# Selective state-space layer followed by a block-quantised gated feed-forward layer

A Trainium2 kernel in raw Bass, and a series of changes to it. Each change is traced through the code, then its result is given.

The 4096 input rows are handled as 8 tiles of 512, and each engine but sync runs its own program through `run`: two opening steps, a loop over the middle steps and two closing steps. Step t does the norm, input projection, convolution and decay scans of tile t, the chunked state-space output of tile t - 1, and the feed-forward layer of tile t - 2. Buffers such as `xf`, `xr`, `u` and `gz` come in pairs chosen by tile parity, while the PSUM banks and the quantisation buffers `qsrc`, `qnrm`, `qsum` and `qout` are shared by all tiles. Every `Event` is a semaphore that only counts up, and a wait asks for the absolute count `item * self.per + n`. The operands of the feed-forward matmuls are rounded in blocks of 16 by adding each scaled value to a large base, which has a floor, and taking the sum from that base again.

## The inputs

The reference program's inputs, by name, type and shape:

~~~text
L0_attn_x: float32 [4, 1024, 256]
L0_attn_W_in: float32 [1024, 256]
L0_attn_conv_w: float32 [512, 1, 4]
L0_attn_conv_b: float32 [512]
L0_attn_W_x: float32 [32, 512]
L0_attn_W_dt: float32 [16, 512]
L0_attn_b_dt: float32 [16]
L0_attn_A_log: float32 [16]
L0_attn_D: float32 [512]
L0_attn_W_out: float32 [256, 512]
L0_ffn_w_gate: float32 [704, 256]
L0_ffn_w_up: float32 [704, 256]
L0_ffn_w_down: float32 [256, 704]
~~~

## The kernel

This version passes the check below. Parts that the changes do not touch are left out, as marked.

~~~python
from contextlib import ExitStack
import concourse.bass as bass
import concourse.mybir as mybir
import numpy as np
F32 = mybir.dt.float32
ACT = mybir.ActivationFunctionType
ALU = mybir.AluOpType
AX = mybir.AxisListType
P = 128
BATCH, SEQ, DM = 4, 1024, 256
DI = 512
NS = 16
TAPS = 4
FF = 704
BLK = 16
EPS = 1e-5
TILE = 512
NT = BATCH * SEQ // TILE
NC = TILE // P
KD = DM // P
ME = DI // P
SUB = 16
NSUB = P // SUB
FK = (FF + P - 1) // P
FLAST = FF - (FK - 1) * P
FPAD = FK * P
GW = [256, 256, FF - 512]
NG = len(GW)
QX = NC * DM
XB, HB = QX // BLK, FF // BLK
BCROWS = 80
BIG = float(2 ** 22)
LOW = 1.5 * BIG
TIE = 1.0 + 2.0 ** -22
CONSTS = {}
_at = 0
for _name, _n in (("ident", P), ("k_mask", P), ("q_mask", P), ("d_mask", P), ("g_lo", P), ("g_hi", P),
                  ("block", P), ("sel_lo", SUB), ("sel_hi", SUB), ("state_sel", NS), ("k_one", TILE), ("q_one", TILE)):
    CONSTS[_name] = (_at, _at + _n)
    _at += _n
NCONST = _at
PARAMS = {}
_at = 0
for _name, _n in (("conv_w", ME * TAPS), ("conv_b", ME), ("D", ME), ("A_log", 1), ("b_dt", 1)):
    PARAMS[_name] = (_at, _at + _n)
    _at += _n
NPARAM = _at
CONV_DONE = [2 * TAPS * (m // 2) + 2 * (TAPS - 1) + m % 2 + 1 for m in range(ME)]
class Event:
    def __init__(self, nc, ctx, name, per):
        self.sem = ctx.enter_context(nc.semaphore(name))
        self.per = per
    def at(self, item, n):
        return item * self.per + n
def wait(engine, event, item, n):
    value = event.at(item, n)
    if not isinstance(value, int) or value > 0:
        engine.wait_ge(event.sem, value)
def build(nc, x, w_in_t, w_bc_t, w_out_t, w_gu, w_down, params, consts, out):
    x_v = x.rearrange("(t c p) d -> t p c d", c=NC, p=P)
    out_v = out.rearrange("(t c p) d -> t p c d", c=NC, p=P)
    ctx = ExitStack()
    with ctx:
        def sb(name, shape, dt=F32):
            return ctx.enter_context(nc.sbuf_tensor(name, shape, dt))
        def bank(name):
            return ctx.enter_context(nc.psum_tensor(name, [P, 512], F32))
        def event(name, per):
            return Event(nc, ctx, name, per)
        cst = sb("cst", [P, NCONST])
        prm = sb("prm", [P, NPARAM])
        carrier = sb("carrier", [P, 1])
        neg_a = sb("neg_a", [P, 1])
        win_t = sb("win_t", [P, KD, 2 * DI])
        wbc_t = sb("wbc_t", [P, ME, BCROWS])
        wout_t = sb("wout_t", [P, ME, DM])
        wgu_t = sb("wgu_t", [P, KD, NG, 512])
        wd_t = sb("wd_t", [P, FK, DM])
        def const(name):
            return cst[:, CONSTS[name][0]:CONSTS[name][1]]
        def param(name):
            return prm[:, PARAMS[name][0]:PARAMS[name][1]]
        ident = const("ident")
        xf = [sb(f"xf{j}", [P, NC, DM]) for j in range(2)]
        xr = [sb(f"xr{j}", [P, NC, DM]) for j in range(2)]
        xn_t = sb("xn_t", [P, KD, TILE])
        xi = sb("xi", [P, ME, TAPS - 1 + TILE])
        u = [sb(f"u{j}", [P, ME, TILE]) for j in range(2)]
        gz = [sb(f"gz{j}", [P, ME, TILE]) for j in range(2)]
# ... lines 90 to 103 left out
        q0s = sb("q0s", [NS, TILE])
        ones = sb("ones", [NS, P])
        kk = [sb(f"kk{j}", [P, TILE]) for j in range(2)]
        z_lo = [sb(f"z_lo{j}", [P, TILE]) for j in range(2)]
# ... lines 108 to 121 left out
        QSH = {"x": XB, "h": HB}
        qsrc = {q: sb(f"{q}q_src", [P, n, BLK]) for q, n in QSH.items()}
        qnrm = {q: sb(f"{q}q_nrm", [P, n, BLK]) for q, n in QSH.items()}
        qabs = {q: sb(f"{q}q_abs", [P, n, BLK]) for q, n in QSH.items()}
        qsum = {q: sb(f"{q}q_sum", [P, n, BLK]) for q, n in QSH.items()}
        qmax = {q: sb(f"{q}q_max", [P, n]) for q, n in QSH.items()}
        qneg = {q: sb(f"{q}q_neg", [P, n]) for q, n in QSH.items()}
# ... lines 129 to 136 left out
        ffn_b = [bank("ffn0"), bank("ffn1")]
        consts_in = event("consts_in", 16)
        wproj_in = event("wproj_in", 16)
        wx_in = event("wx_in", 16)
# ... lines 141 to 154 left out
        proj_read = event("proj_read", 2 * ME + 1)
        conv = event("conv", ME * TAPS + 1)
        u_ready = event("u_ready", ME)
        soft_act = event("soft_act", 4)
# ... lines 159 to 162 left out
        scans = event("scans", 5)
        factors = event("factors", 6)
        ut_ps = event("ut_ps", NC)
        ut_ready = event("ut_ready", NC)
# ... lines 167 to 178 left out
        q_max = {q: event(f"{q}q_max_e", 1) for q in "xh"}
        q_scale = {q: event(f"{q}q_scale_e", 3) for q in "xh"}
        q_norm = {q: event(f"{q}q_norm_e", 1) for q in "xh"}
        q_abs = {q: event(f"{q}q_abs_e", 1) for q in "xh"}
        q_round = {q: event(f"{q}q_round_e", 2) for q in "xh"}
        q_done = {q: event(f"{q}q_done_e", 1) for q in "xh"}
        WX, WH = 3, 2
        w_ps = event("w_ps", 1)
        w_ready = event("w_ready", 1)
        xq_ps = event("xq_ps", KD)
        xq_ready = event("xq_ready", KD)
        gu_ps = event("gu_ps", NG * NC)
        sg_ready = event("sg_ready", NG * NC)
        h_mul = event("h_mul", NG * NC)
        hq_ps = event("hq_ps", 2 * NC)
        hq_ready = event("hq_ready", 3 * NC)
        down_ps = event("down_ps", NC)
        out_ready = event("out_ready", NC)
        w_gu_v = [w_gu[i].rearrange("p (b k) -> p b k", k=BLK) for i in range(WX)]
        w_down_v = [w_down[i].rearrange("p (b k) -> p b k", k=BLK) for i in range(WH)]
        block = ctx.enter_context(nc.Block())
        def run(engine, step):
            step(0, 0, True, False, False)
            step(0, 1, True, True, False)
            with engine.Fori(1, NT // 2) as p:
                step(p, 0, True, True, True)
                step(p, 1, True, True, True)
            step(NT // 2, 0, False, True, True)
            step(NT // 2, 1, False, False, True)
        @block.sync
        def _(sp):
            sp.dma_start(cst[:], consts).then_inc(consts_in.sem, 16)
            sp.dma_start(xf[0][:], x_v[0]).then_inc(xf_in[0].sem, 16)
            sp.dma_start(prm[:], params).then_inc(consts_in.sem, 16)
            sp.dma_start(win_t[:], w_in_t).then_inc(wproj_in.sem, 16)
            sp.dma_start(wbc_t[:], w_bc_t).then_inc(wproj_in.sem, 16)
# ... lines 215 to 217 left out
            def weights():
                for i in range(1, WX):
                    if i < WH:
                        wait(sp, q_norm["h"], i, 0)
                        sp.dma_start(qsrc["h"][:], w_down_v[i]).then_inc(wh_in.sem, 16)
                    wait(sp, w_ready, 4 * i - 2, 0)
                    sp.dma_start(qsrc["x"][:], w_gu_v[i]).then_inc(wx_in.sem, 16)
            def step(p, j, front, back, ffn, follows=True):
# ... lines 226 to 229 left out
                for c in range(NC):
                    if ffn:
                        wait(sp, out_ready, t - 2, c + 1)
                        sp.dma_start(out_v[t - 2][:, c, :], xr[j][:, c, :]).then_inc(out_sent[c].sem, 16)
                    if front:
# ... lines 235 to 237 left out
                    if c == 2 and front:
                        wait(sp, proj_read, t, 6)
                        wait(sp, factors, t - 1, 6)
                        wait(sp, masked, t - 1, 6)
                        for r in range(3):
# ... lines 243 to 259 left out
        def _(pe):
            pe.wait_ge(consts_in.sem, 32)
            def transpose_x(t, j, t0_free, t1_free):
                for k, free in ((0, t0_free), (1, t1_free)):
                    if k == 0:
                        wait(pe, normed[0], t, 1)
                    if free:
                        wait(pe, *free)
                    for c in range(NC):
                        last = pe.transpose(tr_b[k][:, c * P:(c + 1) * P], xf[j][:, c, k * P:(k + 1) * P], ident)
                    last.then_inc(xn_ps.sem, 1)
            def project(t, j, m, pos):
                b = proj_b[(pos + j) % 2]
                if pos == 0:
                    wait(pe, xn_ready, t, KD)
                wait(pe, proj_read, t, pos - 1)
                for k in range(KD):
                    last = pe.matmul(b[:], win_t[:, k, m * P:(m + 1) * P], xn_t[:, k, :],
                                     start=k == 0, stop=k == KD - 1)
                last.then_inc(proj_ps.sem, 1)
            def project_bc(t, j, pos):
                b = proj_b[(pos + j) % 2]
                wait(pe, proj_read, t, pos - 1)
                for m in range(ME):
                    wait(pe, u_ready, t, m + 1)
                    last = pe.matmul(b[0:BCROWS, :], wbc_t[:, m, :], u[j][:, m, :],
                                     start=m == 0, stop=m == ME - 1)
                last.then_inc(proj_ps.sem, 1)
            def chunk_transpose(t, j, c, free):
                wait(pe, *free)
                for m in range(ME):
                    last = pe.transpose(tr_b[0][:, m * P:(m + 1) * P], u[j][:, m, c * P:(c + 1) * P], ident)
                last.then_inc(ut_ps.sem, 1)
            def chunk_m(t, j, c, free):
                s = slice(c * P, (c + 1) * P)
                wait(pe, factors, t, 6)
                wait(pe, *free)
                pe.matmul(tr_b[1][:, 0:P + NS], kk[j][:, s], qq[j][:, c, :], start=True, stop=True)
                pe.matmul(tr_b[1][:, P + NS:P + NS + SUB], z_lo[j][:, s], const("sel_lo"), start=True, stop=False)
                pe.matmul(tr_b[1][:, P + NS:P + NS + SUB], z_hi[j][:, s], const("sel_hi"),
                          start=False, stop=True).then_inc(m_ps.sem, 1)
# ... lines 301 to 316 left out
            def chunk_state(t, c, free):
                wait(pe, *free)
                wait(pe, hs_ready, t, 2 * c + 2)
                for m in range(ME):
                    last = pe.transpose(tr_b[0][0:NS, m * P:(m + 1) * P], hs_t[:, m, :], ident)
                last.then_inc(hs_ps.sem, 1)
            def chunk_out(t, c, free):
                wait(pe, *free)
                wait(pe, yg_ready, t, c + 1)
                for m in range(ME):
                    last = pe.matmul(tr_b[1][:, 0:DM], yg[:, m, :], wout_t[:, m, :], start=m == 0, stop=m == ME - 1)
                last.then_inc(o_ps.sem, 1)
            def transpose_xq(t, t0_free, t1_free):
                src = qout["x"][:].rearrange("p b k -> p (b k)")
                for k, free in ((0, t0_free), (1, t1_free)):
                    if k == 0:
                        wait(pe, q_done["x"], t + WX, 1)
                    wait(pe, *free)
                    for c in range(NC):
                        last = pe.transpose(tr_b[k][:, c * P:(c + 1) * P],
                                            src[:, c * DM + k * P:c * DM + (k + 1) * P], ident)
                    last.then_inc(xq_ps.sem, 1)
            def gate_up(t, c):
                for g in range(NG):
                    if g == 0:
                        wait(pe, xq_ready, t, KD)
                        wait(pe, hq_ready, t, 3 * c)
                    elif g == 1:
                        wait(pe, out_ready, t, c)
                    else:
                        wait(pe, h_mul, t, NG * c + 1)
                    for k in range(KD):
                        last = pe.matmul(ffn_b[g % 2][:, 0:2 * GW[g]], xq_t[:, k, c * P:(c + 1) * P],
                                         wgu_t[:, k, g, 0:2 * GW[g]], start=k == 0, stop=k == KD - 1)
                    last.then_inc(gu_ps.sem, 1)
            def hq_transposes(done, bank_a_free, bank_b_free, done_a, done_b):
                src = qout["h"][:].rearrange("p b k -> p (b k)")
                wait(pe, *done)
                wait(pe, *bank_a_free)
                for k in range(4):
                    last = pe.transpose(ffn_b[1][:, k * P:(k + 1) * P], src[:, k * P:(k + 1) * P], ident)
                last.then_inc(done_a, 1)
                wait(pe, *bank_b_free)
                pe.transpose(ffn_b[0][:, 0:P], src[:, 4 * P:5 * P], ident)
                pe.transpose(ffn_b[0][0:FLAST, P:2 * P], src[:, 5 * P:FF], ident).then_inc(done_b, 1)
            def down(t, c):
                hq_transposes((q_done["h"], WH + NC * t + c, 1), (h_mul, t, NG * c + 2), (h_mul, t, NG * c + 3),
                              hq_ps.sem, hq_ps.sem)
                wait(pe, hq_ready, t, 3 * c + 3)
                for k in range(FK):
                    n = P if k < FK - 1 else FLAST
                    last = pe.matmul(ffn_b[1][:, 0:DM], hq_t[0:n, k, :], wd_t[0:n, k, :],
                                     start=k == 0, stop=k == FK - 1)
                last.then_inc(down_ps.sem, 1)
            def weights():
                n = 0
                src = qout["x"][:].rearrange("p b k -> p (b k)")
                for i in range(WX):
                    wait(pe, q_done["x"], i, 1)
                    for half in range(2):
                        wait(pe, w_ready, n, 0)
                        for r in range(2):
                            for k in range(KD):
                                col = (2 * half + r) * DM + k * P
                                last = pe.transpose(ffn_b[n % 2][:, (KD * r + k) * P:(KD * r + k + 1) * P],
                                                    src[:, col:col + P], ident)
                        last.then_inc(w_ps.sem, 1)
                        n += 1
                    if i < WH:
                        hq_transposes((q_done["h"], i, 1), (w_ready, n, 0), (w_ready, n, 0), w_ps.sem, w_ps.sem)
                        n += 2
# ... lines 388 to 437 left out
        def _(act):
            def ln_root(n, t):
                wait(act, stats[n], t, 2)
                wait(act, newton[n], t, 0)
                act.activation(lnt[n][:, 0, :], lnm[n][:, :, 1], ACT.Ln, bias=EPS).then_inc(lnexp[n].sem, 1)
                wait(act, lnexp[n], t, 1)
                act.activation(lnt[n][:, 1, :], lnt[n][:, 0, :], ACT.Exp, scale=-0.5).then_inc(lnexp[n].sem, 1)
            def x_transposed(t):
                for k in range(KD):
                    wait(act, xn_ps, t, k + 1)
                    act.activation(xn_t[:, k, :], tr_b[k][:], ACT.Copy).then_inc(xn_ready.sem, 1)
            def read_xi(t, j, m):
                wait(act, proj_ps, t, m + 1)
                wait(act, conv, t, 0)
                act.activation(xi[:, m, TAPS - 1:], proj_b[(m + j) % 2][:], ACT.Copy).then_inc(proj_read.sem, 1)
            def read_z(t, j, m, pos):
                wait(act, proj_ps, t, pos + 1)
                wait(act, yg_ready, t - 2, NC)
                act.activation(gz[j][:, m - ME, :], proj_b[(pos + j) % 2][:], ACT.Silu).then_inc(proj_read.sem, 1)
            def read_bc(t, j, pos):
                wait(act, proj_ps, t, pos + 1)
                wait(act, rep_in, t, 0)
                act.activation(bcs[:], proj_b[(pos + j) % 2][0:BCROWS, :], ACT.Identity,
                               bias=param("b_dt")[0:BCROWS, :]).then_inc(proj_read.sem, 1)
            def silu_u(t, j, m):
                wait(act, conv, t, CONV_DONE[m])
                act.activation(u[j][:, m, :], u[j][:, m, :], ACT.Silu).then_inc(u_ready.sem, 1)
            def softplus(t):
# ... lines 466 to 476 left out
            def decay(t):
                wait(act, soft_dve, t, 3)
                wait(act, masked, t, 0)
                wait(act, scans, t, 0)
                act.activation(da[:, 0:TILE], expo[:], ACT.Exp, scale=neg_a[:, 0:1]).then_inc(da_ready.sem, 1)
            def chunk_copies(t, c):
                wait(act, ut_ps, t, c + 1)
                wait(act, y_ps, t, 2 * c)
                act.activation(u_t[:], tr_b[0][:], ACT.Copy).then_inc(ut_ready.sem, 1)
                wait(act, m_ps, t, c + 1)
                act.activation(m_t[:], tr_b[1][:, 0:P + NS], ACT.Copy).then_inc(m_base.sem, 1)
            def chunk_state(t, c):
                wait(act, hs_ps, t, c)
                for b in range(2):
                    wait(act, y_ps, t, 2 * c + b + 1)
                    src = y_b[b][:, 0:2 * (P + NS)].rearrange("p (m n) -> p m n", m=2)[:, :, P:P + NS]
                    act.activation(hs_t[:, 2 * b:2 * b + 2, :], src, ACT.Copy).then_inc(hs_ready.sem, 1)
            def xq_transposed(t):
                for k in range(KD):
                    wait(act, xq_ps, t, k + 1)
                    act.activation(xq_t[:, k, :], tr_b[k][:], ACT.Copy).then_inc(xq_ready.sem, 1)
            def gates(t, c):
                for g in range(NG):
                    wait(act, gu_ps, t, NG * c + g + 1)
                    act.activation(sg[:, 256 * g:256 * g + GW[g]], ffn_b[g % 2][:, 0:GW[g]],
                                   ACT.Silu).then_inc(sg_ready.sem, 1)
            def magnitude(q, n):
                wait(act, q_norm[q], n, 1)
                wait(act, q_round[q], n, 0)
                act.activation(qabs[q][:], qnrm[q][:], ACT.Abs, scale=BIG).then_inc(q_abs[q].sem, 1)
            def hq_copies(dst, w, a, b, ready):
                wait(act, *a)
                act.activation(dst[:, 0:4, w:w + P], ffn_b[1][:].rearrange("p (k n) -> p k n", k=4),
                               ACT.Copy).then_inc(ready, 1)
                wait(act, *b)
                act.activation(dst[:, 4, w:w + P], ffn_b[0][:, 0:P], ACT.Copy).then_inc(ready, 1)
                act.activation(dst[0:FLAST, 5, w:w + P], ffn_b[0][0:FLAST, P:2 * P], ACT.Copy).then_inc(ready, 1)
            def hq_transposed(t, c):
                wait(act, down_ps, t, c)
                hq_copies(hq_t, 0, (hq_ps, t, 2 * c + 1), (hq_ps, t, 2 * c + 2), hq_ready.sem)
            def weights():
                n = ready = 0
                for i in range(WX):
                    magnitude("x", i)
                    if i < WH:
                        magnitude("h", i)
                    for half in range(2):
                        wait(act, w_ps, n + 1, 0)
                        for r in range(2):
                            row = 4 * i + 2 * half + r
                            up, row = divmod(row, FK)
                            g = row // 2
                            w = min(P, GW[g] - (row % 2) * P)
                            o = up * GW[g] + (row % 2) * P
                            src = ffn_b[n % 2][:, KD * r * P:KD * (r + 1) * P].rearrange("p (k n) -> p k n", k=KD)
                            last = act.activation(wgu_t[:, :, g, o:o + w], src[:, :, 0:w], ACT.Copy)
                        last.then_inc(w_ready.sem, 1)
                        n += 1
                    if i < WH:
                        wait(act, w_ps, n + 1, 0)
                        act.activation(wd_t[:, 0:4, i * P:(i + 1) * P],
                                       ffn_b[1][:].rearrange("p (k n) -> p k n", k=4), ACT.Copy).then_inc(w_ready.sem, 1)
                        wait(act, w_ps, n + 2, 0)
                        act.activation(wd_t[:, 4, i * P:(i + 1) * P], ffn_b[0][:, 0:P], ACT.Copy)
                        act.activation(wd_t[0:FLAST, 5, i * P:(i + 1) * P], ffn_b[0][0:FLAST, P:2 * P],
                                       ACT.Copy).then_inc(w_ready.sem, 1)
                        n += 2
# ... lines 544 to 578 left out
                            read_z(t, j, m, m + 1)
                    if ffn:
                        magnitude("h", WH + NC * g + c)
                if front or back:
                    act.preload_act_table_set("natural_log_exp_and_others")
                if front:
                    softplus(t)
                if back:
                    ln_root(1, b)
                if front:
                    decay(t)
                if back:
                    magnitude("x", WX + b)
                if ffn:
                    hq_transposed(g, NC - 1)
                if not ffn and not back:
                    weights()
            act.wait_ge(consts_in.sem, 32)
            act.preload_act_table_set("natural_log_exp_and_others")
            act.activation(neg_a[:], param("A_log"), ACT.Exp).then_inc(nega_set.sem, 1)
            act.wait_ge(nega_set.sem, 1)
            act.activation(neg_a[:], neg_a[:], ACT.Copy, scale=-1.0).then_inc(nega_set.sem, 1)
            act.wait_ge(nega_set.sem, 2)
            run(act, step)
        @block.vector
        def _(dve):
            def ln_stats(n, t, src):
                for c in range(NC):
                    last = dve.bn_stats(lns[n][:, c, :], src[:, c, :])
                last.then_inc(stats[n].sem, 1)
                wait(dve, stats[n], t, 1)
                dve.memset(carrier[:], 0.0)
                for c in range(NC):
                    last = dve.bn_aggr(lnm[n][:, c, :], lns[n][:, c, :])
                last.then_inc(stats[n].sem, 1)
            def ln_apply(n, t, src, dst):
                r = lnt[n][:, 1, :]
                a, b2 = lnt[n][:, 2, :], lnt[n][:, 3, :]
                wait(dve, lnexp[n], t, 2)
                dve.scalar_tensor_tensor(a, lnm[n][:, :, 1], EPS, r, ALU.add, ALU.mult).then_inc(newton[n].sem, 1)
                wait(dve, newton[n], t, 1)
                dve.tensor_tensor(b2, a, r, ALU.mult).then_inc(newton[n].sem, 1)
                wait(dve, newton[n], t, 2)
                dve.tensor_scalar(a, b2, -0.5, 1.5, ALU.mult, ALU.add).then_inc(newton[n].sem, 1)
                wait(dve, newton[n], t, 3)
                dve.tensor_tensor(b2, a, r, ALU.mult).then_inc(newton[n].sem, 1)
                wait(dve, newton[n], t, 4)
                for c in range(NC):
                    last = dve.tensor_scalar(dst[:, c, :], src[:, c, :], lnm[n][:, c, 0:1], lnt[n][:, 3, c:c + 1],
                                             ALU.subtract, ALU.mult)
                last.then_inc(normed[n].sem, 1)
            def convolve(t, j, pair):
                for i in range(TAPS):
                    for n, m in enumerate(pair):
                        k = TAPS - 1 - i
                        w = param("conv_w")[:, m * TAPS + k:m * TAPS + k + 1]
                        src = xi[:, m, k:k + TILE]
                        if i == 0:
                            wait(dve, proj_read, t, m + 1)
                            if m == 0:
                                wait(dve, ut_ps, t - 2, NC)
                                wait(dve, conv, t - 1, ME * TAPS + 1)
                            dve.tensor_scalar(u[j][:, m, :], src, w, param("conv_b")[:, m:m + 1],
                                              ALU.mult, ALU.add).then_inc(conv.sem, 1)
                        else:
                            wait(dve, conv, t, 2 * TAPS * (m // 2) + 2 * (i - 1) + n + 1)
                            dve.scalar_tensor_tensor(u[j][:, m, :], src, w, u[j][:, m, :],
                                                     ALU.mult, ALU.add).then_inc(conv.sem, 1)
            def history(t, j):
                hist = xi[:, :, 0:TAPS - 1]
                wait(dve, conv, t, ME * TAPS)
                if j == 0:
                    dve.tensor_copy(hist, xi[:, :, TILE:TILE + TAPS - 1]).then_inc(conv.sem, 1)
                else:
                    dve.memset(hist, 0.0).then_inc(conv.sem, 1)
            def delta(t):
                wait(dve, soft_act, t, 4)
                dve.scalar_tensor_tensor(onep[:], onep[:], 1.0, expo[:], ALU.subtract,
                                         ALU.subtract).then_inc(soft_dve.sem, 1)
                dve.scalar_tensor_tensor(lnw[:], rep[:, 0, :], 0.0, lnw[:], ALU.max, ALU.add).then_inc(soft_dve.sem, 1)
                wait(dve, soft_dve, t, 2)
                dve.tensor_tensor(expo[:], lnw[:], onep[:], ALU.subtract).then_inc(soft_dve.sem, 1)
                wait(dve, soft_dve, t, 3)
                wait(dve, factors, t, 0)
                dve.tensor_tensor(db[:], expo[:], rep[:, 1, :], ALU.mult).then_inc(db_ready.sem, 1)
            def decay_factors(t, j):
                rev = slice(None, None, -1)
                cc = rep[:, 2, :]
                wait(dve, da_ready, t, 1)
                wait(dve, factors, t, 0)
                wait(dve, y_ps, t - 2, 2 * NC)
                for c in range(NC):
                    last = dve.tensor_tensor_scan(q0s[:, c * P:(c + 1) * P], da[0:NS, c * P:(c + 1) * P], ones[:],
                                                  1.0, ALU.mult, ALU.mult)
                last.then_inc(scans.sem, 1)
                wait(dve, masked, t, 1)
                dve.tensor_tensor_scan(kk[j][:, rev], da_k[:, rev], const("k_one")[:, rev], 0.0,
                                       ALU.mult, ALU.add).then_inc(scans.sem, 1)
                wait(dve, masked, t, 2)
                dve.tensor_tensor_scan(qs[:], da_q[:], const("q_one"), 0.0, ALU.mult, ALU.add).then_inc(scans.sem, 1)
                wait(dve, masked, t, 5)
                dve.tensor_tensor_scan(z_lo[j][:, rev], da_d[:, rev], c_lo[:, rev], 0.0,
                                       ALU.mult, ALU.add).then_inc(scans.sem, 1)
                wait(dve, masked, t, 6)
                dve.tensor_tensor_scan(z_hi[j][:, rev], da_d[:, rev], c_hi[:, rev], 0.0,
                                       ALU.mult, ALU.add).then_inc(scans.sem, 1)
                wait(dve, scans, t, 1)
                dve.tensor_tensor(q0[j][:], q0s[:], cc[0:NS, :], ALU.mult).then_inc(factors.sem, 1)
                dve.tensor_copy(dend[j][:], q0s[:].rearrange("n (c p) -> n c p", p=P)[:, :, P - 1]).then_inc(factors.sem, 1)
                wait(dve, scans, t, 2)
                wait(dve, db_ready, t, 1)
                dve.tensor_tensor(kk[j][:], kk[j][:], db[:], ALU.mult).then_inc(factors.sem, 1)
                wait(dve, scans, t, 3)
                dve.tensor_tensor(qq[j][:, :, 0:P], qs[:].rearrange("n (c p) -> n c p", p=P),
                                  c_q[:].rearrange("n (c p) -> n c p", p=P), ALU.mult).then_inc(factors.sem, 1)
                wait(dve, scans, t, 4)
                dve.tensor_tensor(z_lo[j][:], z_lo[j][:], db[:], ALU.mult).then_inc(factors.sem, 1)
                wait(dve, scans, t, 5)
                dve.tensor_tensor(z_hi[j][:], z_hi[j][:], db[:], ALU.mult).then_inc(factors.sem, 1)
            def chunk_m(t, c):
                wait(dve, m_base, t, c + 1)
                within = tr_b[1][:, P + NS:P + NS + SUB].unsqueeze(1).broadcast_to([P, NSUB, SUB])
                dve.tensor_tensor(m_in[:].rearrange("p (i s) -> p i s", i=NSUB), within,
                                  const("block").rearrange("p (i s) -> p i s", i=NSUB), ALU.mult).then_inc(m_within.sem, 1)
                wait(dve, m_within, t, c + 1)
                dve.tensor_tensor(m_t[:, 0:P], m_t[:, 0:P], m_in[:], ALU.add).then_inc(m_ready.sem, 1)
            def chunk_y(t, j, c):
                wait(dve, hs_ready, t, 2 * c + 2)
                wait(dve, yg_ready, t, c)
                for m in range(ME):
                    o = (m % 2) * (P + NS)
                    last = dve.scalar_tensor_tensor(yd[:, m, :], u[j][:, m, c * P:(c + 1) * P], param("D")[:, m:m + 1],
                                                    y_b[m // 2][:, o:o + P], ALU.mult, ALU.add)
                last.then_inc(yd_ready.sem, 1)
            def chunk_state(t, j, c):
                wait(dve, hs_ps, t, c + 1)
                if j == 0 and c == 0:
                    dve.tensor_copy(h[:], tr_b[0][0:NS, :]).then_inc(h_ready.sem, 1)
                else:
                    wait(dve, h_ready, t, c)
                    dve.scalar_tensor_tensor(h[:], h[:], dend[j][:, c:c + 1], tr_b[0][0:NS, :],
                                             ALU.mult, ALU.add).then_inc(h_ready.sem, 1)
            def residual(t, j, c, item):
                wait(dve, o_ps, t, c + 1)
                wait(dve, xr_in[j][c], item, 16)
                dve.tensor_tensor(xr[j][:, c, :], xr[j][:, c, :], tr_b[1][:, 0:DM], ALU.add).then_inc(x1_ready.sem, 1)
            def scale(q, n):
                dve.tensor_reduce(qmax[q][:], qsrc[q][:], AX.X, ALU.max,
                                  apply_absolute_value=True).then_inc(q_max[q].sem, 1)
                wait(dve, q_max[q], n, 1)
                dve.tensor_scalar(qinv[q][:], qmax[q][:], TIE / 6.0, TIE * 1e-12, ALU.mult, ALU.max).then_inc(q_scale[q].sem, 1)
                wait(dve, q_done[q], n, 0)
                dve.tensor_scalar(qneg[q][:], qmax[q][:], -1.0 / 6.0, -1e-12, ALU.mult, ALU.min).then_inc(q_scale[q].sem, 1)
                wait(dve, q_scale[q], n, 1)
                dve.reciprocal(qinv[q][:], qinv[q][:]).then_inc(q_scale[q].sem, 1)
            def rounding(q, n):
                wait(dve, q_abs[q], n, 1)
                wait(dve, q_done[q], n, 0)
                dve.scalar_tensor_tensor(qsum[q][:], qabs[q][:], LOW, qnrm[q][:], ALU.max,
                                         ALU.add).then_inc(q_round[q].sem, 1)
                wait(dve, q_round[q], n, 1)
                dve.scalar_tensor_tensor(qsum[q][:], qabs[q][:], LOW, qsum[q][:], ALU.max,
                                         ALU.subtract).then_inc(q_round[q].sem, 1)
            def normalise(q, n):
                wait(dve, q_scale[q], n, 3)
                wait(dve, q_round[q], n, 0)
                wait(dve, q_abs[q], n, 0)
                dve.tensor_tensor(qnrm[q][:], qsrc[q][:], qinv[q][:].unsqueeze(2).broadcast_to([P, QSH[q], BLK]),
                                  ALU.mult).then_inc(q_norm[q].sem, 1)
            def gated(t, c):
                for g in range(NG):
                    wait(dve, sg_ready, t, NG * c + g + 1)
                    if g == 0:
                        wait(dve, q_norm["h"], WH + NC * t + c, 0)
                    cols = slice(256 * g, 256 * g + GW[g])
                    dve.tensor_tensor(qsrc["h"][:].rearrange("p b k -> p (b k)")[:, cols], sg[:, cols],
                                      ffn_b[g % 2][:, GW[g]:2 * GW[g]], ALU.mult).then_inc(h_mul.sem, 1)
            def final(t, j, c):
                wait(dve, down_ps, t, c + 1)
                dve.tensor_tensor(xr[j][:, c, :], xr[j][:, c, :], ffn_b[1][:, 0:DM], ALU.add).then_inc(out_ready.sem, 1)
            def weights():
                for i in range(WX):
                    wait(dve, wx_in, i, 16)
                    scale("x", i)
                    normalise("x", i)
                    if i < WH:
                        wait(dve, wh_in, i, 16)
                        scale("h", i)
                    rounding("x", i)
                    if i < WH:
                        rounding("h", i)
# ... lines 770 to 805 left out
                    delta(t)
                if back:
                    wait(dve, xq_ready, b, 0)
                    dst = qsrc["x"][:].rearrange("p b k -> p (b k)").rearrange("p (c d) -> p c d", c=NC)
                    ln_apply(1, b, xr[1 - j], dst)
                    wait(dve, normed[1], b, 1)
                    scale("x", WX + b)
                    normalise("x", WX + b)
                if front:
                    decay_factors(t, j)
                if back:
                    rounding("x", WX + b)
                if ffn:
                    final(g, j, NC - 1)
                if not ffn and not back:
                    weights()
            dve.memset(da[:, TILE:TILE + 1], 0.0)
            dve.memset(ones[:], 1.0)
            dve.memset(xi[:, :, 0:TAPS - 1], 0.0).then_inc(const_set.sem, 1)
            dve.wait_ge(consts_in.sem, 32)
            for j in range(2):
                dve.tensor_copy(qq[j][:, :, P:P + NS], const("state_sel").unsqueeze(1).broadcast_to([P, NC, NS])).then_inc(const_set.sem, 1)
            dve.wait_ge(const_set.sem, 3)
            run(dve, step)
        @block.gpsimd
        def _(pool):
            def by_chunk(ap):
                return ap.rearrange("n (c p) -> n c p", p=P)
            def masks(t):
                def put(dst, src, mask):
                    m = const(mask).unsqueeze(1).broadcast_to([P, NC, P])
                    pool.tensor_tensor(by_chunk(dst[:]), by_chunk(src), m, ALU.mult).then_inc(masked.sem, 1)
                wait(pool, factors, t, 0)
                wait(pool, scans, t, 0)
                wait(pool, da_ready, t, 1)
                put(da_k, da[:, 1:TILE + 1], "k_mask")
                put(da_q, da[:, 0:TILE], "q_mask")
                put(c_q, rep[:, 2, :], "q_mask")
                put(da_d, da[:, 1:TILE + 1], "d_mask")
                put(c_lo, rep[:, 2, :], "g_lo")
                put(c_hi, rep[:, 2, :], "g_hi")
            def gate(t, j, c):
                wait(pool, yd_ready, t, c + 1)
                wait(pool, o_ps, t, c)
                pool.tensor_tensor(yg[:], yd[:], gz[j][:, :, c * P:(c + 1) * P], ALU.mult).then_inc(yg_ready.sem, 1)
            def normalise(q, n):
                wait(pool, q_scale[q], n, 3)
                wait(pool, q_round[q], n, 0)
                wait(pool, q_abs[q], n, 0)
                pool.tensor_tensor(qnrm[q][:], qsrc[q][:], qinv[q][:].unsqueeze(2).broadcast_to([P, QSH[q], BLK]),
                                   ALU.mult).then_inc(q_norm[q].sem, 1)
            def rescale(q, n, *free):
                wait(pool, q_round[q], n, 2)
                if free:
                    wait(pool, *free)
                pool.tensor_tensor(qout[q][:], qsum[q][:], qneg[q][:].unsqueeze(2).broadcast_to([P, QSH[q], BLK]),
                                   ALU.mult).then_inc(q_done[q].sem, 1)
            def step(p, j, front, back, ffn):
                t = 2 * p + j
                b, g = t - 1, t - 2
                for c in range(NC):
                    if back:
                        gate(b, 1 - j, c)
                    if ffn:
                        n = WH + NC * g + c
                        normalise("h", n)
                        wait(pool, hq_ps, g, 2 * c)
                        rescale("h", n)
                if front:
                    masks(t)
                if back:
                    rescale("x", WX + b)
                if not ffn and not back:
                    for i in range(WX):
                        if i < WH:
                            normalise("h", i)
                        rescale("x", i)
                        if i < WH:
                            if i:
                                wait(pool, w_ps, 4 * i, 0)
                            rescale("h", i)
            pool.wait_ge(consts_in.sem, 32)
            run(pool, step)
def layout(a):
    f = np.float32
    def k_tiles(w):
        n, k = w.shape
        return np.ascontiguousarray(w.T.reshape(k // P, P, n).transpose(1, 0, 2))
    w_bc = np.zeros((BCROWS, DI), f)
    w_bc[0:NS] = a["L0_attn_W_dt"]
# ... lines 896 to 901 left out
    def put(name, value):
        params[:value.shape[0], PARAMS[name][0]:PARAMS[name][1]] = value
    put("conv_w", a["L0_attn_conv_w"].reshape(ME, P, TAPS).transpose(1, 0, 2).reshape(P, ME * TAPS))
    put("conv_b", a["L0_attn_conv_b"].reshape(ME, P).T)
    put("D", a["L0_attn_D"].reshape(ME, P).T)
    put("A_log", np.tile(a["L0_attn_A_log"], NSUB)[:, None])
    put("b_dt", a["L0_attn_b_dt"][:, None])
    return {
        "x": a["L0_attn_x"].reshape(BATCH * SEQ, DM), "w_in_t": k_tiles(a["L0_attn_W_in"]), "w_bc_t": k_tiles(w_bc),
        "w_out_t": k_tiles(a["L0_attn_W_out"]), "w_gu": np.ascontiguousarray(w_gu),
        "w_down": a["L0_ffn_w_down"].reshape(DM // P, P, FF), "params": params,
    }
def masks():
    f = np.float32
    i, n = np.divmod(np.arange(P), NS)
    i, n = i[:, None], n[:, None]
    s = np.arange(P)[None, :]
    split = np.where(i == 0, P, SUB * i)
    c = np.zeros((P, NCONST), f)
    def put(name, value):
        c[:, CONSTS[name][0]:CONSTS[name][1]] = value
    put("ident", np.eye(P, dtype=f))
    put("k_mask", s < split - 1)
    put("k_one", np.tile(s == split - 1, NC))
    put("q_mask", (s // SUB == i) & (i > 0))
    put("q_one", np.tile((s == SUB * i - 1) & (i > 0), NC))
    put("d_mask", np.broadcast_to(s % SUB != SUB - 1, (P, P)))
    put("g_lo", s % SUB == i)
    put("g_hi", s % SUB == i + NSUB)
    put("sel_lo", s[:, :SUB] == i)
    put("sel_hi", s[:, :SUB] == i + NSUB)
    put("state_sel", (s[:, :NS] == n) & (i == 0))
    put("block", np.arange(P)[:, None] // SUB == s // SUB)
    return c
_INS = ["x", "w_in_t", "w_bc_t", "w_out_t", "w_gu", "w_down", "params", "consts"]
def kernel(**inputs):
# ... lines 938 to 943 left out
    for name in _INS:
        a = np.ascontiguousarray(arrays[name])
        given[f"in_{name}"] = a
        args.append(nc.dram_tensor(f"in_{name}", a.shape, mybir.dt.from_np(a.dtype), kind="ExternalInput").ap())
    out = nc.dram_tensor("out", (BATCH * SEQ, DM), F32, kind="ExternalOutput").ap()
    build(nc, *args, out)
    r = run_bass_kernel_spmd(nc, [given], core_ids=[0])
    return r.results[0]["out"].reshape(BATCH, SEQ, DM)
~~~

## The check

Each version is built for the chip and then run in the instruction-level simulator with its race detector on. The run must end, and the outputs must be finite and agree with the reference within bounds. A version can fail by a data race (a PSUM bank conflict among them), a semaphore race, a deadlock, NaN or inf, wrong values, a read of memory that it has not written, or a refusal by the build. The simulator fills memory that was never written with NaN and refuses most reads of bytes that still belong to an earlier tile.

## Change 1, to the kernel above

~~~diff
--- before.py
+++ after.py
@@ -869,7 +869,6 @@
                     if ffn:
                         n = WH + NC * g + c
                         normalise("h", n)
-                        wait(pool, hq_ps, g, 2 * c)
                         rescale("h", n)
                 if front:
                     masks(t)
~~~

The change removes the gpsimd wait on `hq_ps` that stood before `rescale("h", n)` in the per-chunk loop. Two things are to be checked: whether the transposes of the previous chunk finish reading `qout["h"]` before `rescale` overwrites it, and whether the same order holds at `c` equal to 0, where the last reader belongs to the previous tile or to `weights`.

`rescale("h", n)` still waits for `q_round`. `rounding` waits for `q_abs`, `magnitude` for `q_norm`, `normalise` for `q_scale`, and `scale` reduces the `qsrc["h"]` that `gated(t, c)` wrote. `gated` waits for `sg_ready` from `gates`, which waits for `gu_ps` from `gate_up(t, c)`. There `wait(pe, hq_ready, t, 3 * c)` asks for 12t + 3c. `hq_copies` adds three per chunk, and its last two for chunk c - 1 follow a wait for `hq_ps` at 8t + 2c. That count means both transpose groups of chunk c - 1 have read `qout["h"]`.

At c = 0 of a later tile, the scalar engine's previous step ended with `hq_transposed(g, NC - 1)`, which waited for all 8 `hq_ps` increments of the earlier tile. `magnitude("h", WH + NC * g + c)` stands behind it, on a queue that the Trainium skill's PSUM page calls strict FIFO. For tile 0 it stands behind the scalar engine's `weights()`, which at i = 1 has n = 6 and waits for `w_ps` at n + 2 = 8, the count after the last transposes of `qout["h"]` there.

Verdict: it passes the check.

Result: the version passed the check.

## Change 2, to the kernel above

~~~diff
--- before.py
+++ after.py
@@ -47,11 +47,12 @@
 NPARAM = _at
 CONV_DONE = [2 * TAPS * (m // 2) + 2 * (TAPS - 1) + m % 2 + 1 for m in range(ME)]
 class Event:
-    def __init__(self, nc, ctx, name, per):
+    def __init__(self, nc, ctx, name, per, setup=0):
         self.sem = ctx.enter_context(nc.semaphore(name))
         self.per = per
+        self.setup = setup
     def at(self, item, n):
-        return item * self.per + n
+        return item * self.per + n + self.setup
 def wait(engine, event, item, n):
     value = event.at(item, n)
     if not isinstance(value, int) or value > 0:
@@ -65,8 +66,8 @@
             return ctx.enter_context(nc.sbuf_tensor(name, shape, dt))
         def bank(name):
             return ctx.enter_context(nc.psum_tensor(name, [P, 512], F32))
-        def event(name, per):
-            return Event(nc, ctx, name, per)
+        def event(name, per, setup=0):
+            return Event(nc, ctx, name, per, setup)
         cst = sb("cst", [P, NCONST])
         prm = sb("prm", [P, NPARAM])
         carrier = sb("carrier", [P, 1])
@@ -193,7 +194,7 @@
         hq_ps = event("hq_ps", 2 * NC)
         hq_ready = event("hq_ready", 3 * NC)
         down_ps = event("down_ps", NC)
-        out_ready = event("out_ready", NC)
+        out_ready = event("out_ready", NC, setup=1)
         w_gu_v = [w_gu[i].rearrange("p (b k) -> p b k", k=BLK) for i in range(WX)]
         w_down_v = [w_down[i].rearrange("p (b k) -> p b k", k=BLK) for i in range(WH)]
         block = ctx.enter_context(nc.Block())
@@ -340,7 +341,6 @@
                 for g in range(NG):
                     if g == 0:
                         wait(pe, xq_ready, t, KD)
-                        wait(pe, hq_ready, t, 3 * c)
                     elif g == 1:
                         wait(pe, out_ready, t, c)
                     else:
@@ -512,7 +512,6 @@
                 act.activation(dst[:, 4, w:w + P], ffn_b[0][:, 0:P], ACT.Copy).then_inc(ready, 1)
                 act.activation(dst[0:FLAST, 5, w:w + P], ffn_b[0][0:FLAST, P:2 * P], ACT.Copy).then_inc(ready, 1)
             def hq_transposed(t, c):
-                wait(act, down_ps, t, c)
                 hq_copies(hq_t, 0, (hq_ps, t, 2 * c + 1), (hq_ps, t, 2 * c + 2), hq_ready.sem)
             def weights():
                 n = ready = 0
~~~

The change gives `Event` a `setup` offset, sets it to 1 for `out_ready`, and removes the `hq_ready` wait in `gate_up` and the `down_ps` wait in `hq_transposed`. Two things are to be checked: whether `gate_up` writes `ffn_b[0]` only after `hq_copies` has read it, and whether `out_ready` receives every increment that its waits now count.

`hq_copies` for chunk c - 1 reads `ffn_b[0]` and brings `hq_ready` to 12t + 3c. `down(t, c - 1)` waits for that same count before its matmuls. `gate_up(t, c)` at g == 1 needs the `final` of chunk c - 1, which needs the `down_ps` of that `down`, so the `down` call precedes the whole of `gate_up(t, c)` on the tensor engine. The Trainium skill's TensorE page has matmuls start and complete in program order, so the g == 0 write follows the reads.

With `setup=1` every wait on `out_ready` asks for one more, while `final` still adds 4 per tile and the `ones` memset adds nothing. At t = 0, c = 0, g == 1 the tensor engine asks for 0 + 0 + 1 = 1 and finds 0.

By then `gu_ps` is 1. `gates` needs 2 for g = 1, so `sg_ready` stays at 1, and `gated` needs 2. The first `final` needs `down_ps` at 1, and `down` comes after `gate_up`. The tensor engine waits for the vector engine, that for the scalar engine, and that for the tensor engine.

Verdict: it deadlocks.

Result: the version deadlocked.

~~~text
DeadlockException: Deadlock detected!
simulate(): machine quiescent with 15 timeline(s) still parked — deadlock:
  Core 0: ACT waits for PE, PE waits for DVE, DVE waits for ACT.
  The program has branches, so an instruction said to be still to come may never run.
  Core 0: ACT is stuck at I-2146 (Activation, kernel.py:501): gu_ps (Sem172) is 1 and must be >= 2. PE I-788 (Matmult, kernel.py:349) adds 1 on each pass of its loop, and PE is stuck in that loop at I-792; 47 more instructions would add to it.
  Core 0: PE is stuck at I-792 (Matmult, kernel.py:349): out_ready (Sem178) is 0 and must be >= 1. DVE I-3443 (TensorTensor, kernel.py:757) would add 1, but comes 45 instructions after I-3340, where DVE is stuck; 15 more instructions would add to it.
[cut]
~~~

## Change 3, to the kernel above

~~~diff
--- before.py
+++ after.py
@@ -734,10 +734,10 @@
             def rounding(q, n):
                 wait(dve, q_abs[q], n, 1)
                 wait(dve, q_done[q], n, 0)
-                dve.scalar_tensor_tensor(qsum[q][:], qabs[q][:], LOW, qnrm[q][:], ALU.max,
+                dve.scalar_tensor_tensor(qsum[q][:], qabs[q][:], BIG, qnrm[q][:], ALU.max,
                                          ALU.add).then_inc(q_round[q].sem, 1)
                 wait(dve, q_round[q], n, 1)
-                dve.scalar_tensor_tensor(qsum[q][:], qabs[q][:], LOW, qsum[q][:], ALU.max,
+                dve.scalar_tensor_tensor(qsum[q][:], qabs[q][:], BIG, qsum[q][:], ALU.max,
                                          ALU.subtract).then_inc(q_round[q].sem, 1)
             def normalise(q, n):
                 wait(dve, q_scale[q], n, 3)
~~~

The change replaces `LOW` with `BIG` as the floor in both instructions of `rounding`. Two things are to be checked: whether the first instruction's sum in `qsum` is rounded at the intended spacing for every value and sign of `qnrm`, and whether the second instruction's subtraction leaves in `qsum` exactly the negated rounded value that `rescale` multiplies by `qneg`.

`magnitude` sets `qabs` to |`qnrm`| * 2^22, and the first instruction forms max(`qabs`, floor) + `qnrm` in float32. Spacing is 0.5 from 2^22 to 2^23, 1 up to 2^24 and 2 above, so magnitudes below 2, below 4 and up to 6 get steps 0.5, 1 and 2. For magnitudes below 1 the floor `BIG` is 2^22 itself, the lower edge of a binade. A `qnrm` of 0.3 gives 4194304.3, which rounds to 4194304.5, a value of 0.5. A `qnrm` of -0.3 gives 4194303.7, below 2^22, where spacing is 0.25, and rounds to 4194303.75, a value of -0.25 where the grid has -0.5.

The second instruction subtracts `qsum` from the same base, which is exact, so it leaves the negated value, here 0.25, and `rescale` carries it on.

Negative values between -1 and 0 thus land on quarter steps. One such step is 1/24 of the block's maximum, and it enters both weight operands and both activation operands of the feed-forward matmuls. The outputs leave the reference.

Verdict: it gives wrong values.

Result: the version gave wrong values.

~~~text
output 0 (4, 1024, 256): relative error 5.563e-02 (under 2e-2 is asked for); farthest at (0, 502, 254): 2.8160181045532227 for 2.2043561935424805
~~~
